# A change to a kernel

A Trainium2 kernel in raw Bass. Each change is traced through the code before it is run; then its result is given, and at the end why.

## The inputs

From the reference program:

~~~python
kernel_name = 'mk_vit_tower_cls_d1_tok_img512_r4_04ffef'
~~~

The reference program's inputs, by name, type and shape:

~~~text
x: float32 [64, 2, 104, 104]
cls_tok: float32 [1, 1, 128]
L0_tok_gamma: float32 [10, 104, 104]
L0_tok_beta: float32 [10, 104, 104]
L0_tok_W: float32 [128, 10, 8, 8]
L0_tok_b: float32 [128]
L0_attn_x_mark_enc: float32 [32, 128, 4]
L0_attn_x_dec: float32 [32, 64, 128]
L0_attn_x_mark_dec: float32 [32, 64, 4]
L0_attn_edge_index: int32 [2, 1024]
L0_attn_W1: float32 [1, 4]
L0_attn_b1: float32 [4]
L0_attn_W2: float32 [4, 4]
L0_attn_b2: float32 [4]
L0_attn_Wp: float32 [128, 640]
L0_attn_bp: float32 [128]
L0_ffn_ln_g: float32 [128]
L0_ffn_ln_b: float32 [128]
L0_ffn_Wq: float32 [128, 128]
L0_ffn_Wk: float32 [128, 128]
L0_ffn_Wv: float32 [128, 128]
L0_ffn_Wo: float32 [128, 128]
L0_ffn_qn_g: float32 [64]
L0_ffn_kn_g: float32 [64]
L0_ffn_gate_W: float32 [128, 8]
L0_ffn_gate_b: float32 [8]
L0_ffn_W1: float32 [8, 128, 512]
L0_ffn_b1: float32 [8, 512]
L0_ffn_W2: float32 [8, 512, 128]
L0_ffn_b2: float32 [8, 128]
~~~

## The kernel

This version passes the check below. Parts that the changes do not touch are left out, as marked.

~~~python
from contextlib import ExitStack
import concourse.bass as bass
from concourse import mybir
F32 = mybir.dt.float32
F16 = mybir.dt.float16
I32 = mybir.dt.int32
ALU = mybir.AluOpType
ACT = mybir.ActivationFunctionType
AX = mybir.AxisListType
B, C, S = 64, 2, 104
HP, PATCH = 4, 8
NP = S // PATCH
FRAME = S + 2 * HP
NG1 = FRAME // PATCH
SHIFTS = 5
D = 128
TOK = NP * NP + 1
NB = 4
G = B // NB
T = NB * TOK
TH = T // 2
QC = TOK // 2
TILES = T // QC
H, DH = 2, 64
E, FF = 8, 512
CH = FF // D
SLOTS = E * CH
GATE_PARTS = ((0, 1), (1, 4), (4, E))
LAG = 3
NHID, NPART = 3, 4
# ... lines 31 to 47 left out
           "roots2": 33, "cast": 34, "hx": 36, "hx_lo": 36}
QK_0 = {"q": 38, "sums_q": 40, "k": 40, "sums_k": 42, "root0": 44, "root1": 44, "root2": 44, "wide": 45,
        "cast": 46, "kn": 48}
FIRST_1 = {"fix0": 46, "fix1": 47, "fix2": 48, "fix3": 49, "mean": 50, "dev": 52, "sq": 53, "var": 54, "root0": 56,
# ... lines 52 to 65 stand in the diff
KP = C * PATCH * PATCH
R1, R0 = 4, 3
COL_B1, COL_TB, COL_BP, COL_LNG, COL_LNB, COL_CLS, COL_QN, COL_KN = 0, 32, 33, 34, 35, 36, 37, 38
PACK_A = {"gamma": SHIFTS * NP * NP, "conv_w": SHIFTS * D}
PACK_B = {"beta": SHIFTS * NP * NP, "cols": 39, "scal": 28, "wp": 5 * D, "wv": D, "wo": D,
          "wqk": 2 * D, "gate_w": E, "gate_b": E, "b2": E}
def vit_tower(nc, first1, first0, cells1, cells0, pack_a, pack_b, edge, w1, w2, out):
    with ExitStack() as ctx:
        def sb(name, shape, dt=F32):
            return ctx.enter_context(nc.sbuf_tensor(name, shape, dt))
        def sem(name):
            return ctx.enter_context(nc.semaphore(name))
        bank = [ctx.enter_context(nc.psum_tensor(f"pair{i}", [128, 2, 512], F32)) for i in range(4)]
        hid_ps = bank[0:2]
        eo_ps = bank[2]
        fr_ps = bank[3]
# ... lines 82 to 91 left out
        for name, layout in (("pack_a", PACK_A), ("pack_b", PACK_B)):
            whole = sb(name + "_sb", [128, sum(layout.values())])
# ... lines 94 to 98 left out
        gam, conv_w, beta, cols, scal = (packs[n] for n in ("gamma", "conv_w", "beta", "cols", "scal"))
        wp_t, wv_s, wo_s, wqk_s = (packs[n] for n in ("wp", "wv", "wo", "wqk"))
# ... lines 101 to 114 left out
        adj_h, adj_l, plain_h, plain_l = (sb(n, [128, D], F16) for n in ("adj_h", "adj_l", "plain_h", "plain_l"))
        gcn_m = sb("gcn_m", [128, 4 * D])
        gcn_c = sb("gcn_c", [128, 1])
        wqk_h, wqk_l = (sb(n, [128, 2 * D], F16) for n in ("wqk_h", "wqk_l"))
        wv_h, wv_l = (sb(n, [128, D], F16) for n in ("wv_h", "wv_l"))
# ... lines 120 to 142 left out
        def take(n, whole=area):
# ... lines 144 to 179 left out
        N1, N0 = NG1 * BZ, NP * BZ
        sum_x, sum_sq, rim_x, rim_sq = (take(N1) for _ in range(4))
        sq1 = [take(N1) for _ in range(2)]
        row1 = [take(N1) for _ in range(R1)]
        row0 = [take(N0) for _ in range(R0)]
        xg = [take(N0) for _ in range(XG)]
        assert at[0] <= AREA, at[0]
# ... lines 187 to 193 stand in the diff
        all1_in, all0_in, mul_a, shift_a, conv_a, tok_a, sums_a, edge_step, rim_step = map(
            sem, ("all1_in", "all0_in", "mul_a", "shift_a", "conv_a", "tok_a", "sums_a", "edge_step", "rim_step"))
        part_step, part_ps, img_step = ([sem(f"{n}{k}") for k in "az"] for n in ("part_step", "part_ps", "img_step"))
        shift_done = sem("shift_done")
        pe_prep, act_prep, dve_prep, pool_prep = map(sem, ("pe_prep", "act_prep", "dve_prep", "pool_prep"))
        stat_step, mul_done = map(sem, ("stat_step", "mul_done"))
        conv_done, tok_done = map(sem, ("conv_done", "tok_done"))
        mean_ps, dev_ready, sq_ready, var_ps = map(sem, ("mean_ps", "dev_ready", "sq_ready", "var_ps"))
        var_out, root_ready, root_step, root_cast = (
            {kind: sem(f"{n}_{kind}") for kind in ROOTS}
            for n in ("var_out", "root_ready", "root_step", "root_cast"))
        tokh_ready, tokl_ready, xn_ready, xnh_ready, xnl_ready = map(
            sem, ("tokh_ready", "tokl_ready", "xn_ready", "xnh_ready", "xnl_ready"))
        g_ps, h1_ready, gcn_ps, h2_ready = map(sem, ("g_ps", "h1_ready", "gcn_ps", "h2_ready"))
        mean2_ps, dev2_ready, sq2_ready, var2_ps = map(sem, ("mean2_ps", "dev2_ready", "sq2_ready", "var2_ps"))
        hx_ready, hxh_ready, hxl_ready, split_step = map(sem, ("hx_ready", "hxh_ready", "hxl_ready", "split_step"))
# ... lines 210 to 218 left out
        gate_in = [sem(f"gate_in{n}") for n in range(len(GATE_PARTS))]
        hid_ps_ready, hid_ready, hhi_act, hhi_dve = map(sem, ("hid_ps_ready", "hid_ready", "hhi_act", "hhi_dve"))
        hlo_ready, chunk_used, tmp_ready = map(sem, ("hlo_ready", "chunk_used", "tmp_ready"))
        half_used, half_ready, base_done, out_done = map(sem, ("half_used", "half_ready", "base_done", "out_done"))
        PREP_PE, PREP_ACT, PREP_DVE = 8, 7, 22
# ... lines 224 to 230 left out
        def score_ps_at(b):
            return hid_ps[b // 2][0:QC, :, (b % 2) * 3 * QC:(b % 2 + 1) * 3 * QC]
        def hi_on_act(slot):
            return slot % CH > 0
        def his(g, slot):
            return g * (SLOTS - E) + len([n for n in range(slot) if hi_on_act(n)])
        def steps_in(slots, slot):
# ... lines 238 to 245 stand in the diff
        @block.sync
        def _(sp):
# ... lines 248 to 254 stand in the diff
                if p >= R0:
                    sp.wait_ge(mul_done, SHIFTS * (p - R0 + 1))
                sp.dma_start(row0[p % R0], cells0[p]).then_inc(row0_in[p % R0], 16)
            def weights(e):
                if e >= 2:
                    sp.wait_ge(wlo_done, 2 * (e - 1))
                for k, w in enumerate((w1, w2)):
                    sp.dma_start(staged[e][k], w[:, e * FF:(e + 1) * FF]).then_inc(w_in[e], 16)
            sp.dma_start(all0, first0).then_inc(all0_in, 16)
            sp.dma_start(all1, first1).then_inc(all1_in, 16)
            sp.dma_start(packs["pack_b"][:, :], pack_b).then_inc(pack_b_in, 16)
# ... lines 266 to 271 stand in the diff
                if p == W_ROW:
                    sp.wait_ge(pe_prep, PREP_PE)
                    sp.wait_ge(dve_prep, PREP_DVE)
                    weights(0)
# ... lines 276 to 278 left out
            def gates(g, later=True):
                sp.wait_ge(gt_ready, g + 1)
                sp.dma_start(gate_dram, gt_t[:, :]).then_inc(gate_out, 16)
                sp.wait_ge(gate_out, 16 * (g + 1))
                if later:
                    sp.wait_ge(tmp_ready, g * E)
                for n, (e0, e1) in enumerate(GATE_PARTS):
                    sp.dma_start(gbc[:, e0 * T:e1 * T], gate_dram[e0 * TILES:e1 * TILES, :].rearrange("r q -> (r q)")
                                 .partition_broadcast(128)).then_inc(gate_in[n], 16)
# ... lines 288 to 301 left out
        def _(pool):
# ... lines 303 to 309 left out
            for n, v in enumerate((EPS_TOK, EPS_LN, EPS_LN * EPS_LN, EPS_L2)):
# ... lines 311 to 317 left out
            pool.affine_select(out=mask[:, :], in_=mask[:, :], compare_op=ALU.is_ge, fill=MASKED,
                               base=0, pattern=[[-1, QC]], channel_multiplier=1).then_inc(pool_prep, 1)
            pool.memset(mean_16[:, :], 1.0 / D).then_inc(pool_prep, 1)
            pool.wait_ge(pool_prep, 15)
# ... lines 322 to 336 stand in the diff
            def split(e):
                pool.wait_ge(w_in[e], 32)
                for k, (hi, lo) in enumerate(((w1h, w1l), (w2h, w2l))):
                    w, src = slice(e * FF, (e + 1) * FF), staged[e][k]
# ... lines 341 to 349 stand in the diff
                    pool.wait_ge(tmp_ready, g * E + e + 1)
                    if e == 0:
                        pool.wait_ge(base_done, 16 * (g + 1))
                    if e or later:
                        pool.wait_ge(out_done, 16 * (g * E + e))
                    if g == 0 and e + 4 < E:
                        split(e + 4)
                    pool.dma_start(out[:, g * T:(g + 1) * T], tmp[e % 2], accum_op=ALU.add).then_inc(out_done, 16)
                    if e == 1 and ahead:
                        tokens_lo(g + 2)
            for g in range(G):
                weigh(g, later=g > 0, ahead=g < G - 2)
        @block.scalar
        def _(act):
            act.dma_start(edge_i[:, :], edge).then_inc(edge_in, 16)
            act.dma_start(packs["pack_a"][:, :], pack_a).then_inc(pack_a_in, 16)
            def prep_evac(p):
# ... lines 367 to 374 left out
                if p == 4:
                    act.wait_ge(pe_prep, 4)
                    nc.scalar.activation(adj, hid_ps[0][:, 0, 0:128], ACT.Copy).then_inc(act_prep, 1)
                if p == 5:
                    act.wait_ge(pe_prep, 6)
                    nc.scalar.activation(gcn_c[:, :], hid_ps[0][:, 0, 128:129], ACT.Identity,
                                         bias=col(COL_BP)).then_inc(act_prep, 1)
                if p == 6:
                    act.wait_ge(pe_prep, 8)
                    nc.scalar.activation(att_b[:, 0:3], hid_ps[0][:, 0, 256:259], ACT.Copy).then_inc(act_prep, 1)
                    act.wait_ge(dve_prep, PREP_DVE)
                    nc.scalar.activation(att_b[:, 3:4], hid_ps[0][:, 0, 256:257], ACT.Identity,
                                         scale=gq[:, 1:2]).then_inc(act_prep, 1)
            def squares(a):
                act.wait_ge(row1_in[a % R1], 16 * (a // R1 + 1))
                if a == 0:
                    nc.scalar.activation(sum_sq, row1[0], ACT.Square).then_inc(xsq_done, 1)
# ... lines 392 to 398 stand in the diff
                for n, func in enumerate((ACT.Copy, ACT.Square)):
                    for b in range(BA):
                        if n:
                            act.wait_ge(sums_a, b + 1)
                        nc.scalar.activation(junk[b], all1.rearrange("p (c b) -> p b c", b=BA)[:, b, :], func,
                                             accum_out=stats[0][:, n * BA + b:n * BA + b + 1]).then_inc(sums_a, 1)
            def tokens_first(c):
                r0, r1 = CHUNKS[c]
                act.wait_ge(conv_a, c + 1)
                dst = ht[:, 0:BA * TOK].rearrange("p (b t) -> p t b", t=TOK)[:, 1 + r0 * NP:1 + r1 * NP, :]
                nc.scalar.activation(dst, chunk_ps(c).rearrange("p (j b) -> p j b", b=BA), ACT.Copy).then_inc(tok_a, 1)
            def tokens_out(p, j):
# ... lines 411 to 417 stand in the diff
                                     bias=eps[0:QC, at:at + 1], scale=scale).then_inc(var_out[kind], 1)
            def early(g, step):
                if step == "tok_hi":
                    act.wait_ge(fixed, NB * (g + 1))
                    nc.scalar.activation(two(part_h), tokens(g), ACT.Copy).then_inc(tokh_ready, 1)
# ... lines 423 to 427 left out
                if step[:4] == "relu":
                    c = int(step[4])
                    act.wait_ge(g_ps, g + 1)
                    nc.scalar.activation(two(h1[:, c * T:(c + 1) * T]), halves(fr_ps), ACT.Relu,
                                         bias=scal[:, 4 + c:5 + c], scale=scal[:, c:c + 1]).then_inc(h1_ready, 1)
# ... lines 433 to 478 left out
            def attention(g, later, ahead):
                for b in range(NB):
                    values_evac(g, b, later)
                for b in range(NB):
                    exps(g, b)
                nc.scalar.activation(primer[:, :], eps[0:1, 0:1], ACT.Gelu_apprx_tanh)
                o_evac(g, 0)
                y_evac(g, 0)
                o_evac(g, 1)
                y_evac(g, 1)
                if ahead:
                    graph(g + 1, "sq2")
                act.wait_ge(lg_step, 3 * (g + 1))
                nc.scalar.activation(lge[:, :], lg[:, :], ACT.Tanh, scale=0.5).then_inc(lge_ready, 1)
# ... lines 493 to 523 left out
            sums_first()
            act.wait_ge(pack_b_in, 16)
            nc.scalar.activation(ht[:, :].rearrange("p (b t) -> p t b", t=TOK)[:, 0, :],
                                 col(COL_CLS).broadcast_to([128, B]), ACT.Copy).then_inc(tok_a, 1)
# ... lines 528 to 538 stand in the diff
                        tokens_out(p, j)
                if n in ACT_PREP:
# ... lines 541 to 551 stand in the diff
            ffn(G - 2, False)
            attention(G - 1, True, False)
            for slot in range(SLOTS):
                experts(G - 1, slot)
        @block.tensor
        def _(pe):
            mm, tr = nc.tensor.matmul, nc.tensor.transpose
            def prepare(p):
                if p == 1:
# ... lines 561 to 563 left out
                    for n, src in enumerate((gam, beta)):
                        for s in range(SHIFTS):
                            last = mm(hid_ps[0][:, n, 0:NP * NP], conv_w[:, s * D:(s + 1) * D],
                                      src[:, s * NP * NP:(s + 1) * NP * NP], start=(s == 0), stop=(s == SHIFTS - 1))
# ... lines 568 to 579 left out
                if p == 4:
                    pe.wait_ge(act_prep, 4)
                    mm(hid_ps[1][:, 0, :], adj, wp_t[:, D:5 * D], start=True, stop=True).then_inc(pe_prep, 1)
                    for k in range(4):
                        last = mm(hid_ps[0][:, 0, D:D + 1], wp_t[:, (k + 1) * D:(k + 2) * D], scal[:, 24 + k:25 + k],
                                  start=(k == 0), stop=(k == 3))
                    last.then_inc(pe_prep, 1)
                if p == 5:
                    pe.wait_ge(act_prep, 5)
                    mm(hid_ps[0][:, 0, 2 * D:2 * D + 1], wqk_s[:, 0:D], col(COL_LNB), start=True, stop=True)
                    mm(hid_ps[0][:, 0, 2 * D + 1:2 * D + 2], wqk_s[:, D:2 * D], col(COL_LNB), start=True, stop=True).then_inc(pe_prep, 1)
                    mm(hid_ps[0][:, 0, 2 * D + 2:2 * D + 3], wv_s, col(COL_LNB), start=True, stop=True).then_inc(pe_prep, 1)
            def conv_first():
                for shift in range(SHIFTS):
                    pe.wait_ge(mul_a, shift + 1)
                    for c, (r0, r1) in enumerate(CHUNKS):
                        last = mm(chunk_ps(c), conv_w[:, shift * D:(shift + 1) * D],
                                  ag[shift % 2][:, r0 * NP * BA:r1 * NP * BA],
                                  start=(shift == 0), stop=(shift == SHIFTS - 1))
                        if shift == SHIFTS - 1:
                            last.then_inc(conv_a, 1)
                    if shift < SHIFTS - 1:
                        last.then_inc(shift_a, 1)
            def conv(n):
                p, shift = divmod(n, SHIFTS)
                pe.wait_ge(mul_done, n + 1)
# ... lines 606 to 614 stand in the diff
                if shift < SHIFTS - 1:
                    last.then_inc(shift_done, 1)
            def image_stats(part, n, ps):
                pe.wait_ge(part_step[part], 3)
                mm(ps, count_m[:, :], stats[part][:, 0:2 * n], start=True, stop=True).then_inc(part_ps[part], 1)
            def both(lhs, rhs, start=True, stop=True):
                for j in range(2):
                    last = mm(fr_ps[:, j, 0:TH], lhs, rhs[:, j, :], start=start, stop=stop)
                return last
# ... lines 624 to 627 left out
            def means(src):
                for t in range(TILES):
                    last = mm(fr_ps[0:QC, 0, t:t + 1], src[:, t * QC:(t + 1) * QC], mean_m[:, 0:1],
                              start=True, stop=True)
                return last
            def cast_roots(g, kind):
# ... lines 634 to 637 left out
                for t in range(TILES):
# ... lines 639 to 643 left out
                    last = tr(fr_ps[:, t // NB, (t % NB) * QC:(t % NB + 1) * QC], rows, ident[0:QC, 0:QC])
                last.then_inc(root_cast[kind], 1)
            def early(g, step, later=True):
# ... lines 647 to 651 left out
                if step == "mean" and later:
# ... lines 653 to 660 left out
                    cast_roots(g, "ln1")
                if step == "edges":
                    pe.wait_ge(split_step, 2)
                    pe.wait_ge(xnl_ready, g + 1)
# ... lines 665 to 671 stand in the diff
                    last = both(gcn_m[:, step * D:(step + 1) * D], two(h1[:, step * T:(step + 1) * T]),
                                start=False, stop=(step == 3))
                    if step == 3:
                        last.then_inc(gcn_ps, 1)
# ... lines 676 to 683 left out
            def of_hx(c):
                both(wqk_h[:, c:c + D], two(xh_h), stop=False)
                both(wqk_h[:, c:c + D], two(xh_l), start=False, stop=False)
                return both(wqk_l[:, c:c + D], two(xh_h), start=False)
            def queries_keys(g, step):
                def sums(n, src):
                    for t in range(TILES):
                        c = SUMS_AT + 2 * (n * TILES + t)
                        last = mm(fr_ps[0:QC, 0, c:c + 2], src[:, t * QC:(t + 1) * QC],
# ... lines 693 to 697 left out
                if step == "sums_q":
                    pe.wait_ge(ss_ready, 2 * g + 1)
                    pe.wait_ge(q_ready, g + 1)
                    sums(0, sqq)
                if step == "k":
                    of_hx(D).then_inc(k_ps, 1)
                if step == "sums_k":
                    pe.wait_ge(k_ready, g + 1)
                    pe.wait_ge(ss_ready, 2 * (g + 1))
                    sums(1, sqk).then_inc(ss_ps, 1)
                if step == "cast":
                    cast_roots(g, "qk")
            def values(g, b, later):
                if b == 0 and later:
# ... lines 712 to 717 stand in the diff
                        last = mm(hid_ps[b // 2][0:QC, b % 2, k * D:(k + 1) * D],
                                  x_part[:, t * QC:(t + 1) * QC], w_part[:, :], start=(n == 0), stop=(n == 2))
                last.then_inc(vp_ps, 1)
            def scores(g, m):
# ... lines 722 to 724 left out
                for b in (2 * m, 2 * m + 1):
                    ps = score_ps_at(b)
                    for c in range(2):
                        w = (c + 1) * QC
                        for h in range(H):
                            p = slice(h * DH, (h + 1) * DH)
                            mm(ps[:, h, c * QC:c * QC + w], qs[p, (2 * b + c) * QC:(2 * b + c + 1) * QC],
                               kb[p, b * TOK:b * TOK + w], start=(b == 2 * m and c == 0), stop=False)
                for h in range(H):
                    corners = hid_ps[m][0:QC, h, 0:2 * 3 * QC].rearrange("p (i j n) -> p i j n", i=2, j=3)[:, :, 0:3:2, :]
                    last = mm(corners, identb[:, :], mask[:, :].unsqueeze(1).unsqueeze(1).broadcast_to([QC, 2, 2, QC]),
                              start=False, stop=True)
                last.then_inc(score_ps, 1)
            def turn_probs(g, b, later):
# ... lines 739 to 743 left out
                for n in range(3 * H):
                    last = tr(eo_ps[0:QC, b % 2, n * QC:(n + 1) * QC],
                              probs[:, b * SCORE + n * QC:b * SCORE + (n + 1) * QC], ident[0:QC, 0:QC])
                last.then_inc(pt_ps, 1)
            def weigh(g, b):
                pe.wait_ge(pt_ready, g * NB + b + 1)
                for k in range(2):
                    for h in range(H):
# ... lines 752 to 754 left out
                        last = mm(hid_ps[0][h * DH:(h + 1) * DH, b // 2, y0 + k * QC:y0 + TOK], vp[:, v0:v0 + DH],
# ... lines 756 to 764 left out
            def attention(g, later, ahead):
                def graph_of(*steps):
                    if ahead:
                        for step in steps:
                            graph(g + 1, step)
                for b in range(LAG if later else 0, NB):
                    values(g, b, later)
                scores(g, 0)
                graph_of("plain", 0)
                scores(g, 1)
                graph_of(1, 2)
                turn_probs(g, 0, later)
                turn_probs(g, 1, later)
                graph_of(3)
                weigh(g, 0)
                turn_probs(g, 2, later)
                weigh(g, 1)
                turn_probs(g, 3, later)
                weigh(g, 2)
                project(g, 0)
                weigh(g, 3)
                graph_of("mean2")
                project(g, 1)
                pe.wait_ge(pt_ready, NB * (g + 1))
                for t in range(TILES):
                    if t % NB == 0:
                        pe.wait_ge(y_ready, 2 * g + t // NB + 1)
                    last = mm(eo_ps[0:QC, 0, t * E:(t + 1) * E], y32[:, t * QC:(t + 1) * QC], gate_ws,
                              start=True, stop=True)
                last.then_inc(logit_ps, 1)
            def experts_in(g, slot):
# ... lines 796 to 803 left out
                for j in range(2):
                    if slot == 0:
                        pe.wait_ge(yl_ready, 2 * g + j + 1)
                    for i, (lhs, rhs) in enumerate(((w1h, yh), (w1h, yl), (w1l, yh))):
                        last = mm(hid_ps[slot % 2][:, j, 0:TH], lhs[:, w], rhs[:, j * TH:(j + 1) * TH],
                                  start=(i == 0), stop=(i == 2))
                last.then_inc(hid_ps_ready, 1)
            def experts_out(g, m):
# ... lines 812 to 820 left out
                for j in range(2):
                    if j and m and m % CH == 0:
                        pe.wait_ge(tmp_ready, g * E + m // CH)
                    for i, (lhs, rhs) in enumerate(((w2h, hh[m % NPART]), (w2h, hl[m % NPART]), (w2l, hh[m % NPART]))):
                        last = mm(eo_ps[:, j, 0:TH], lhs[:, w], rhs[:, j * TH:(j + 1) * TH],
# ... lines 826 to 846 left out
            def chain(n):
# ... lines 848 to 853 left out
                for step in steps_in(FIRST_1, n):
                    early(1, step, later=False)
            conv_first()
            prepare(1)
            for n in range(POINTS):
                conv(n)
                if n == 1:
                    pe.wait_ge(tok_a, 1 + len(CHUNKS))
                    image_stats(0, BA, fr_ps[:, 0, 0:2 * BA])
                chain(n)
                if n in PE_PREP:
# ... lines 865 to 873 stand in the diff
            ffn(G - 2, False)
            attention(G - 1, True, False)
            for slot in range(SLOTS + LAG):
                if slot < SLOTS:
# ... lines 878 to 883 left out
        def _(dve):
            v = nc.vector
            def prepare(p):
# ... lines 887 to 894 left out
                if p == 1:
                    dve.wait_ge(pe_prep, 2)
                    v.tensor_reduce(deg[:, 0:1], hid_ps[1][:, 0, 0:D], AX.X, ALU.add).then_inc(dve_prep, 1)
                if p == 2:
                    dve.wait_ge(act_prep, 3)
                    v.reciprocal(deg[:, 2:3], deg[:, 1:2]).then_inc(dve_prep, 1)
                    dve.wait_ge(dve_prep, 2)
                    v.tensor_scalar(adj_n, hid_ps[1][:, 0, 0:D], deg[:, 2:3], None, ALU.mult).then_inc(dve_prep, 1)
                if p == 3:
                    dve.wait_ge(pe_prep, 3)
                    v.tensor_scalar(adj_t[:, :], hid_ps[1][:, 1, 0:D], deg[:, 2:3], None, ALU.mult).then_inc(dve_prep, 1)
                    dve.wait_ge(dve_prep, 4)
# ... lines 907 to 915 stand in the diff
                            if k == 0:
                                v.tensor_scalar(dst, src, w, None, ALU.mult).then_inc(dve_prep, 1)
# ... lines 918 to 939 stand in the diff
                cells = all1.rearrange("p (i j b) -> p i j b", i=NG1, b=BA)
                centre = all0.rearrange("p (i j b) -> p i j b", i=NP, b=BA)
                for shift, (src, r, c) in enumerate(((centre, 0, 0), (cells, 1, 0), (cells, 1, 1), (cells, 0, 0), (cells, 0, 1))):
                    if shift == 1:
                        dve.wait_ge(all1_in, 16)
                    if shift >= 2:
                        dve.wait_ge(shift_a, shift - 1)
                    gv = gam_v[:, shift].unsqueeze(3).broadcast_to([128, NP, NP, BA])
                    v.tensor_tensor(ag[shift % 2].rearrange("p (i j b) -> p i j b", i=NP, b=BA),
                                    src[:, r:r + NP, c:c + NP, :], gv, ALU.mult).then_inc(mul_a, 1)
            def sums_first():
                cells = all1.rearrange("p (i j b) -> p i j b", i=NG1, b=BA)
                rim = edge_a.rearrange("p (n k c b) -> p n k c b", n=2, k=4, b=BA)
                side, corners, rims = (stats[0][:, k * BA:(k + 2) * BA].rearrange("p (n b) -> p n b", n=2) for k in (2, 4, 6))
                whole = stats[0][:, 0:2 * BA]
                v.tensor_copy(rim[:, 0, 0:2], cells[:, 0:NG1:NP, :, :]).then_inc(edge_step, 1)
                v.tensor_copy(rim[:, 0, 2:4], cells[:, :, 0:NG1:NP, :].rearrange("p i k b -> p k i b")).then_inc(edge_step, 1)
                dve.wait_ge(edge_step, 2)
                half = 4 * NG1 * BA
                v.tensor_tensor(edge_a[:, half:], edge_a[:, 0:half], edge_a[:, 0:half], ALU.mult).then_inc(edge_step, 1)
                dve.wait_ge(edge_step, 3)
                v.tensor_reduce(rims, edge_a.rearrange("p (n c b) -> p n b c", n=2, b=BA), AX.X, ALU.add).then_inc(edge_step, 1)
                v.tensor_tensor(side, rim[:, :, 0, 0, :], rim[:, :, 0, NP, :], ALU.add).then_inc(edge_step, 1)
                v.tensor_tensor(corners, rim[:, :, 1, 0, :], rim[:, :, 1, NP, :], ALU.add).then_inc(edge_step, 1)
                dve.wait_ge(edge_step, 6)
                v.tensor_tensor(side, side, corners, ALU.add).then_inc(part_step[0], 1)
                dve.wait_ge(part_step[0], 1)
                v.scalar_tensor_tensor(side, rims, -2.0, side, ALU.mult, ALU.add).then_inc(part_step[0], 1)
# ... lines 968 to 983 stand in the diff
                v.scalar_tensor_tensor(side_sums, side_sums, -2.0, rims, ALU.mult, ALU.add).then_inc(part_step[1], 1)
                dve.wait_ge(part_step[1], 2)
                v.scalar_tensor_tensor(stat[:, 0:2 * BZ], sums, 5.0, side_sums, ALU.mult, ALU.add).then_inc(part_step[1], 1)
            def image_factors(part, n, b0, ps):
                mean, var, root, half = (stats[part][:, (k + 2) * n:(k + 3) * n] for k in range(4))
                scale, shift, step = img[:, b0:b0 + n], img[:, B + b0:B + b0 + n], img_step[part]
                dve.wait_ge(part_ps[part], 1)
                v.tensor_copy(mean, ps[:, 0:n]).then_inc(step, 1)
                dve.wait_ge(step, 1)
                v.tensor_tensor(half, mean, mean, ALU.mult).then_inc(step, 1)
                dve.wait_ge(step, 2)
                v.tensor_tensor(var, ps[:, n:2 * n], half, ALU.subtract).then_inc(step, 1)
                dve.wait_ge(step, 3)
                v.tensor_scalar(var, var, EPS_TOK, None, ALU.add).then_inc(step, 1)
                dve.wait_ge(step, 4)
                v.tensor_scalar(root.bitcast(I32), var.bitcast(I32), -0.5, float(RSQRT_SEED),
                                ALU.mult, ALU.add).then_inc(step, 1)
                for k in range(3):
                    dve.wait_ge(step, 5 + 3 * k)
                    v.scalar_tensor_tensor(half, root, -0.5, root, ALU.mult, ALU.mult).then_inc(step, 1)
                    dve.wait_ge(step, 6 + 3 * k)
                    v.tensor_tensor(half, half, var, ALU.mult).then_inc(step, 1)
                    dve.wait_ge(step, 7 + 3 * k)
                    v.scalar_tensor_tensor(scale if k == 2 else root, half, 1.5, root, ALU.add, ALU.mult).then_inc(step, 1)
                dve.wait_ge(step, 14)
                v.scalar_tensor_tensor(shift, mean, -1.0, scale, ALU.mult, ALU.mult).then_inc(step, 1)
            def gammas(n):
                p, shift = divmod(n, SHIFTS)
                upper, lower = row1[p % R1], row1[(p + 1) % R1]
                src, c0 = ((row0[p % R0], 0), (lower, 0), (lower, 1), (upper, 0), (upper, 1))[shift]
# ... lines 1014 to 1019 left out
                if n >= XG:
                    q, last = divmod(n - XG, SHIFTS)
# ... lines 1022 to 1101 left out
            def normalise(g, b):
# ... lines 1103 to 1105 left out
                for c in range(2):
                    for h in range(H):
# ... lines 1108 to 1110 left out
                        last = v.tensor_scalar(p, p, rs[:, n:n + 1], None, ALU.mult)
# ... lines 1112 to 1123 left out
            def attention(g, later, ahead):
                maxima(g, 0)
                maxima(g, 1)
                normalise(g, 0)
                normalise(g, 1)
                turned(g, 0)
                normalise(g, 2)
                turned(g, 1)
                normalise(g, 3)
                if ahead:
                    graph(g + 1, "h2")
                turned(g, 2)
                turned(g, 3)
                y_parts(g, 0)
                if ahead:
                    graph(g + 1, "dev2")
                y_parts(g, 1)
                dve.wait_ge(logit_ps, g + 1)
                lg3 = lg[:, :].rearrange("p (t e) -> p t e", e=E)
                v.tensor_tensor(lg3, eo_ps[0:QC, 0, 0:TILES * E].rearrange("p (t e) -> p t e", e=E),
                                gate_bs.unsqueeze(1).broadcast_to([QC, TILES, E]), ALU.add).then_inc(lg_step, 1)
                dve.wait_ge(lg_step, 3 * g + 1)
                v.tensor_reduce(gm[:, 0:TILES], lg3, AX.X, ALU.max).then_inc(lg_step, 1)
                dve.wait_ge(lg_step, 3 * g + 2)
                v.tensor_tensor(lg3, lg3, gm[:, 0:TILES].unsqueeze(2).broadcast_to([QC, TILES, E]),
                                ALU.subtract).then_inc(lg_step, 1)
                dve.wait_ge(lge_ready, g + 1)
                lge3 = lge[:, :].rearrange("p (t e) -> p t e", e=E)
                v.tensor_scalar(lg[:, :], lge[:, :], -1.0, 1.0, ALU.mult, ALU.add).then_inc(gate_step, 1)
                dve.wait_ge(gate_step, 6 * g + 1)
                v.reciprocal(lg[:, :], lg[:, :]).then_inc(gate_step, 1)
                dve.wait_ge(gate_step, 6 * g + 2)
                v.scalar_tensor_tensor(lge[:, :], lge[:, :], 1.0, lg[:, :], ALU.add, ALU.mult).then_inc(gate_step, 1)
                dve.wait_ge(gate_step, 6 * g + 3)
                v.tensor_reduce(gm[:, TILES:2 * TILES], lge3, AX.X, ALU.add).then_inc(gate_step, 1)
                dve.wait_ge(gate_step, 6 * g + 4)
                v.reciprocal(gm[:, 0:TILES], gm[:, TILES:2 * TILES]).then_inc(gate_step, 1)
                dve.wait_ge(gate_step, 6 * g + 5)
                v.tensor_tensor(gts[:, :].rearrange("p (e t) -> p t e", e=E), lge3,
                                gm[:, 0:TILES].unsqueeze(2).broadcast_to([QC, TILES, E]),
                                ALU.mult).then_inc(gate_step, 1)
            def gates(g, step, later):
                if step == "turned":
                    dve.wait_ge(gt_ps, g + 1)
                    if later:
                        dve.wait_ge(gate_out, 16 * g)
                    v.tensor_copy(gt_t[:, :], eo_ps[0:E * TILES, 0, 0:QC]).then_inc(gt_ready, 1)
# ... lines 1171 to 1188 stand in the diff
                    if j:
                        dve.wait_ge(chunk_used, g * SLOTS + (e + 1) * CH)
                    v.scalar_tensor_tensor(tmp[e % 2][:, j * TH:(j + 1) * TH], eo_ps[:, j, 0:TH], b2_s[:, e:e + 1],
                                           gbc[:, e * T + j * TH:e * T + (j + 1) * TH], ALU.add, ALU.mult).then_inc(done, 1)
            def expert_slot(g, slot, later):
                if slot >= LAG and (slot - LAG) % CH == CH - 1:
                    weigh(g, (slot - LAG) // CH, later)
                if slot < SLOTS:
                    experts(g, slot)
            def ffn(g, successor=True, ahead=True, later=True):
                for slot in range(SLOTS + LAG):
                    expert_slot(g, slot, later)
                    for step in steps_in(GATE_SLOTS, slot):
                        gates(g, step, later)
# ... lines 1203 to 1210 left out
            def chain(n):
                for step in steps_in(FIRST_0, n):
                    if step == "tail":
                        image_factors(0, BA, 0, fr_ps[:, 0, 0:2 * BA])
                        dve.wait_ge(img_step[0], 15)
                        dve.wait_ge(tok_a, 1 + len(CHUNKS))
                        dve.wait_ge(act_prep, 2)
# ... lines 1218 to 1223 left out
                for step in steps_in(FIRST_1, n):
                    early(1, step)
            prepare(0)
            gammas_first()
# ... lines 1228 to 1245 stand in the diff
                ffn(g - 1)
                attention(g, True, True)
            ffn(G - 2, ahead=False)
            attention(G - 1, True, False)
# ... lines 1250 to 1295 left out
~~~

## The check

Each version is built for the chip and then run in the instruction-level simulator with its race detector on. The run must end, and the outputs must be finite and agree with the reference within bounds. A version can fail by a data race, a semaphore race, a deadlock, NaN or inf, wrong values, a read of memory that it has not written, or a refusal by the build. The simulator fills memory that was never written with NaN and refuses most reads of bytes that still belong to an earlier tile.

## Change 1, to the kernel above

~~~diff
--- before.py
+++ after.py
@@ -52,14 +52,17 @@
            "root1": 56, "root2": 56, "cast": 57, "xn": 59, "xn_lo": 59, "edges": 61, "relu0": 62, "relu1": 62,
            "relu2": 62, "relu3": 62}
 RSQRT_SEED = 0x5F3759DF
-W_ROW = 8
+W_ROW = 6
+W_SPLIT = (9, 11)
 BA = 2 * NB
 BZ = B - BA
 CHUNKS = ((0, 4), (4, 7), (7, 10), (10, NP))
 CELLS = ((0, 7), (7, NP))
 XG = 6
+ALONE = 4
 PE_PREP = {7: 2, 10: 3, 14: 4, 19: 5}
-DVE_PREP = {4: 1, 6: 2, 9: 3, 17: 5}
+DVE_PREP = {4: 1, 6: 2, 9: 3, 17: 5, 18: 6, 20: 7, 25: 8, 28: 9}
+DVE_SUMS = {60: 0, 61: 1, 62: 2, 63: 3, 64: 4}
 ACT_PREP = {3: 3, 11: 4, 15: 5, 20: 6}
 MASKED = -1e30
 COUNT = C * SHIFTS * S * S
@@ -187,7 +190,7 @@
         consts_ready, pack_a_in, pack_b_in, edge_in = map(sem, ("consts_ready", "pack_a_in", "pack_b_in", "edge_in"))
         row1_in = [sem(f"row1_in{k}") for k in range(R1)]
         row0_in = [sem(f"row0_in{k}") for k in range(R0)]
-        xsum_done, xsq_done, sqsum_done = map(sem, ("xsum_done", "xsq_done", "sqsum_done"))
+        xrow_in, xsum_done, xsq_done, sqsum_done = map(sem, ("xrow_in", "xsum_done", "xsq_done", "sqsum_done"))
         fix_step, fixed = map(sem, ("fix_step", "fixed"))
         whi_done, wlo_done, oh_step = map(sem, ("whi_done", "wlo_done", "oh_step"))
         w_in = [sem(f"w_in{e}") for e in range(E)]
@@ -238,8 +241,9 @@
             return [step for step, n in slots.items() if n == slot]
         def chunk_ps(c):
             return (eo_ps, fr_ps)[c // 2][:, c % 2, 0:(CHUNKS[c][1] - CHUNKS[c][0]) * NP * BA]
-        def cells_ps(j):
-            return eo_ps[:, j, 0:(CELLS[j][1] - CELLS[j][0]) * BZ]
+        def cells_ps(p, j):
+            pair = hid_ps[0] if p > ALONE and p % 2 else eo_ps
+            return pair[:, j, 0:(CELLS[j][1] - CELLS[j][0]) * BZ]
         POINTS = NP * SHIFTS
         LATE = range(POINTS, POINTS + 20)
         block = ctx.enter_context(nc.Block())
@@ -248,7 +252,6 @@
             def load1(a):
                 if a >= R1:
                     sp.wait_ge(mul_done, SHIFTS * (a - R1 + 1))
-                    sp.wait_ge(xsum_done, a - R1 + 2)
                     sp.wait_ge(xsq_done, a - R1 + 2)
                 sp.dma_start(row1[a % R1], cells1[a]).then_inc(row1_in[a % R1], 16)
             def load0(p):
@@ -266,6 +269,8 @@
             load0(0)
             load1(1)
             load1(0)
+            for dst in (sum_x, rim_x):
+                sp.dma_start(dst, cells1[0]).then_inc(xrow_in, 16)
             for p in range(1, NP):
                 load1(p + 1)
                 load0(p)
@@ -322,15 +327,6 @@
             pool.tensor_copy(ident16[:, :], ident[:, :]).then_inc(pool_prep, 1)
             pool.wait_ge(pool_prep, 16)
             pool.tensor_copy(identb[:, :], ident[0:QC, 0:QC]).then_inc(consts_ready, 1)
-            for a in range(NG1):
-                pool.wait_ge(row1_in[a % R1], 16 * (a // R1 + 1))
-                if a == 0:
-                    pool.tensor_copy(sum_x, row1[0]).then_inc(xsum_done, 1)
-                    pool.tensor_copy(rim_x, row1[0]).then_inc(xsum_done, 1)
-                else:
-                    pool.wait_ge(xsum_done, a + 1)
-                    pool.tensor_tensor(sum_x, sum_x, row1[a % R1], ALU.add).then_inc(xsum_done, 1)
-            pool.tensor_tensor(rim_x, rim_x, row1[NP % R1], ALU.add).then_inc(xsum_done, 1)
             def tokens_lo(g):
                 pool.wait_ge(tokh_ready, g - 1)
                 pool.tensor_tensor(two(part_l), tokens(g), two(part_h), ALU.subtract).then_inc(tokl_ready, 1)
@@ -341,9 +337,26 @@
                     pool.tensor_copy(hi[:, w], src).then_inc(whi_done, 1)
                     pool.wait_ge(whi_done, 2 * e + k + 1)
                     pool.tensor_tensor(lo[:, w], src, hi[:, w], ALU.subtract).then_inc(wlo_done, 1)
-            pool.wait_ge(part_step[0], 3)
-            pool.wait_ge(conv_a, len(CHUNKS))
-            for e in range(4):
+            for a in range(1, NG1):
+                if a == 1:
+                    pool.wait_ge(xrow_in, 32)
+                else:
+                    pool.wait_ge(xsum_done, 16 * (a - 1))
+                pool.dma_start(sum_x, cells1[a], accum_op=ALU.add).then_inc(xsum_done, 16)
+                if a == NP:
+                    pool.dma_start(rim_x, cells1[a], accum_op=ALU.add).then_inc(rim_step, 16)
+                pool.wait_ge(xsq_done, a + 2)
+                if a > 1:
+                    pool.wait_ge(sqsum_done, 16 * (a - 1))
+                pool.dma_start(sum_sq, sq1[a % 2], accum_op=ALU.add).then_inc(sqsum_done, 16)
+                if a == NP:
+                    pool.dma_start(rim_sq, sq1[a % 2], accum_op=ALU.add).then_inc(rim_step, 16)
+                if a in W_SPLIT:
+                    if a == W_SPLIT[0]:
+                        pool.wait_ge(part_step[0], 3)
+                        pool.wait_ge(conv_a, len(CHUNKS))
+                    split(W_SPLIT.index(a))
+            for e in range(len(W_SPLIT), 4):
                 split(e)
             def weigh(g, later=True, ahead=True):
                 for e in range(E):
@@ -392,7 +405,7 @@
                     nc.scalar.activation(rim_sq, row1[0], ACT.Square).then_inc(xsq_done, 1)
                     return
                 if a >= 3:
-                    act.wait_ge(sqsum_done, a - 2)
+                    act.wait_ge(sqsum_done, 16 * (a - 2))
                 nc.scalar.activation(sq1[a % 2], row1[a % R1], ACT.Square).then_inc(xsq_done, 1)
             def sums_first():
                 act.wait_ge(all1_in, 16)
@@ -411,7 +424,7 @@
                 act.wait_ge(conv_done, 2 * p + j + 1)
                 t0, t1 = (1 + p * NP + c for c in CELLS[j])
                 dst = ht[:, BA * TOK:].rearrange("p (b t) -> p t b", t=TOK)[:, t0:t1, :]
-                nc.scalar.activation(dst, cells_ps(j).rearrange("p (j b) -> p j b", b=BZ), ACT.Copy).then_inc(tok_done, 1)
+                nc.scalar.activation(dst, cells_ps(p, j).rearrange("p (j b) -> p j b", b=BZ), ACT.Copy).then_inc(tok_done, 1)
             def var_evac(g, kind, ready, n, scale, at, first=0):
                 act.wait_ge(ready, g + 1)
                 nc.scalar.activation(root_in[:, ROOTS[kind]], fr_ps[0:QC, 0, first:first + n], ACT.Identity,
@@ -528,11 +541,12 @@
             for c in range(len(CHUNKS)):
                 tokens_first(c)
             squares(0)
+            squares(1)
             prep_evac(2)
             for n in range(POINTS):
                 p, shift = divmod(n, SHIFTS)
-                if shift == 0:
-                    squares(p + 1)
+                if shift == 0 and p + 2 < NG1:
+                    squares(p + 2)
                 chain(n)
                 if shift == SHIFTS - 1:
                     for j in range(2):
@@ -541,11 +555,9 @@
                     prep_evac(ACT_PREP[n])
             for n in LATE:
                 chain(n)
-            act.wait_ge(xsum_done, NG1 + 2)
-            act.wait_ge(sqsum_done, NG1)
             act.wait_ge(mul_done, POINTS)
+            act.wait_ge(stat_step, 8)
             attention(0, False, True)
-            act.wait_ge(stat_step, 8)
             with act.Fori(1, G - 1) as g:
                 ffn(g - 1, True)
                 attention(g, True, True)
@@ -606,9 +618,13 @@
                 for j, (c0, c1) in enumerate(CELLS):
                     if shift == 0 and p == 0:
                         pe.wait_ge(tok_a, 1 + 2)
-                    if shift == 0 and p:
+                    if shift == 0 and 0 < p <= ALONE:
                         pe.wait_ge(tok_done, 2 * (p - 1) + j + 1)
-                    last = mm(cells_ps(j), conv_w[:, shift * D:(shift + 1) * D], xg[n % XG][:, c0 * BZ:c1 * BZ],
+                    if shift == 0 and p == ALONE + 1:
+                        pe.wait_ge(act_prep, PREP_ACT)
+                    if shift == 0 and p > ALONE + 1:
+                        pe.wait_ge(tok_done, 2 * (p - 2) + j + 1)
+                    last = mm(cells_ps(p, j), conv_w[:, shift * D:(shift + 1) * D], xg[n % XG][:, c0 * BZ:c1 * BZ],
                               start=(shift == 0), stop=(shift == SHIFTS - 1))
                     if shift == SHIFTS - 1:
                         last.then_inc(conv_done, 1)
@@ -665,7 +681,7 @@
                     of_xn(adj_h[:, :], adj_l[:, :]).then_inc(g_ps, 1)
             def graph(g, step):
                 if step == "plain":
-                    pe.wait_ge(split_step, 8)
+                    pe.wait_ge(split_step, 4)
                     pe.wait_ge(h1_ready, 4 * (g + 1))
                     of_xn(plain_h[:, :], plain_l[:, :], stop=False)
                 if step in range(4):
@@ -712,6 +728,8 @@
                     pe.wait_ge(hhi_act, his(g, 0) - 1)
                 if b == 2 and later:
                     pe.wait_ge(hhi_act, his(g, 0))
+                if b == 3 and not later:
+                    pe.wait_ge(img_step[1], 3)
                 for k in range(2):
                     t = 2 * b + k
                     for n, (x_part, w_part) in enumerate(((xh_h, wv_h), (xh_l, wv_h), (xh_h, wv_l))):
@@ -865,9 +883,9 @@
                     prepare(PE_PREP[n])
             for n in LATE:
                 chain(n)
+            image_stats(1, BZ, hid_ps[1][:, 1, 0:2 * BZ])
+            pe.wait_ge(tok_done, 2 * NP - 2)
             attention(0, False, True)
-            pe.wait_ge(dev2_ready, 2)
-            image_stats(1, BZ, fr_ps[:, 1, 0:2 * BZ])
             with pe.Fori(1, G - 1) as g:
                 ffn(g - 1, True)
                 attention(g, True, True)
@@ -907,9 +925,9 @@
                     v.tensor_copy(adj_h[:, :], adj_t[:, :]).then_inc(split_step, 1)
                     dve.wait_ge(split_step, 1)
                     v.tensor_tensor(adj_l[:, :], adj_t[:, :], adj_h[:, :], ALU.subtract).then_inc(split_step, 1)
-                if p == 5:
+                if p in (5, 6):
                     dve.wait_ge(pe_prep, 5)
-                    for k in range(4):
+                    for k in (2 * p - 10, 2 * p - 9):
                         src = hid_ps[1][:, 0, k * D:(k + 1) * D]
                         for c in range(4):
                             dst, w = gcn_m[:, c * D:(c + 1) * D], scal[:, 8 + 4 * c + k:9 + 4 * c + k]
@@ -918,22 +936,16 @@
                             else:
                                 dve.wait_ge(dve_prep, 4 + 4 * (k - 1) + c + 1)
                                 v.scalar_tensor_tensor(dst, src, w, dst, ALU.mult, ALU.add).then_inc(dve_prep, 1)
-                    for n, (src, hi, lo) in enumerate((
-                            (wqk_s, wqk_h, wqk_l), (wv_s, wv_h, wv_l), (wp_t[:, 0:D], plain_h, plain_l))):
-                        v.tensor_copy(hi[:, :], src).then_inc(split_step, 1)
-                        dve.wait_ge(split_step, 2 * n + 3)
-                        v.tensor_tensor(lo[:, :], src, hi[:, :], ALU.subtract).then_inc(split_step, 1)
+                if p in (7, 8, 9):
+                    src, hi, lo = ((wp_t[:, 0:D], plain_h, plain_l), (wqk_s, wqk_h, wqk_l), (wv_s, wv_h, wv_l))[p - 7]
+                    v.tensor_copy(hi[:, :], src).then_inc(split_step, 1)
+                    dve.wait_ge(split_step, 2 * p - 11)
+                    v.tensor_tensor(lo[:, :], src, hi[:, :], ALU.subtract).then_inc(split_step, 1)
+                if p == 7:
                     v.tensor_scalar(gq[:, 0:1], col(COL_QN), float(DH) ** 0.5, None, ALU.mult).then_inc(dve_prep, 1)
                     dve.wait_ge(dve_prep, 21)
                     v.tensor_tensor(gq[:, 1:2], gq[:, 0:1], col(COL_KN), ALU.mult).then_inc(dve_prep, 1)
             gam_v = gam.rearrange("p (s i j) -> p s i j", s=SHIFTS, i=NP)
-            def square_sum(a):
-                dve.wait_ge(xsq_done, a + 2)
-                if a >= 2:
-                    dve.wait_ge(sqsum_done, a - 1)
-                v.tensor_tensor(sum_sq, sum_sq, sq1[a % 2], ALU.add).then_inc(sqsum_done, 1)
-                if a == NP:
-                    v.tensor_tensor(rim_sq, rim_sq, sq1[a % 2], ALU.add).then_inc(sqsum_done, 1)
             def gammas_first():
                 dve.wait_ge(pack_a_in, 16)
                 dve.wait_ge(all0_in, 16)
@@ -968,16 +980,22 @@
                 dve.wait_ge(part_step[0], 2)
                 dve.wait_ge(sums_a, 2 * BA)
                 v.scalar_tensor_tensor(whole, whole, 5.0, stats[0][:, 2 * BA:4 * BA], ALU.mult, ALU.add).then_inc(part_step[0], 1)
-            def sums_rest():
+            def sums_rest(k):
                 stat = stats[1]
-                dve.wait_ge(xsum_done, NG1 + 2)
-                dve.wait_ge(sqsum_done, NG1)
-                sums, rims, side_sums, side_rims = (stat[:, k * 2 * BZ:(k + 1) * 2 * BZ] for k in (1, 2, 3, 0))
-                for n, (whole, rim) in enumerate(((sum_x, rim_x), (sum_sq, rim_sq))):
-                    for a, full, side in ((whole, sums, side_sums), (rim, rims, side_rims)):
-                        v.tensor_reduce(full[:, n * BZ:(n + 1) * BZ], a.rearrange("p (c b) -> p b c", b=BZ),
-                                        AX.X, ALU.add).then_inc(stat_step, 1)
-                        v.tensor_tensor(side[:, n * BZ:(n + 1) * BZ], a[:, 0:BZ], a[:, N1 - BZ:N1], ALU.add).then_inc(stat_step, 1)
+                sums, rims, side_sums, side_rims = (stat[:, n * 2 * BZ:(n + 1) * 2 * BZ] for n in (1, 2, 3, 0))
+                if k < 4:
+                    if k == 0:
+                        dve.wait_ge(xsum_done, 16 * NP)
+                    if k == 1:
+                        dve.wait_ge(sqsum_done, 16 * NP)
+                    if k == 2:
+                        dve.wait_ge(rim_step, 32)
+                    n, a = k % 2, (sum_x, sum_sq, rim_x, rim_sq)[k]
+                    full, side = (sums, side_sums) if k < 2 else (rims, side_rims)
+                    v.tensor_reduce(full[:, n * BZ:(n + 1) * BZ], a.rearrange("p (c b) -> p b c", b=BZ),
+                                    AX.X, ALU.add).then_inc(stat_step, 1)
+                    v.tensor_tensor(side[:, n * BZ:(n + 1) * BZ], a[:, 0:BZ], a[:, N1 - BZ:N1], ALU.add).then_inc(stat_step, 1)
+                    return
                 dve.wait_ge(stat_step, 8)
                 v.scalar_tensor_tensor(rims, rims, -2.0, side_rims, ALU.mult, ALU.add).then_inc(part_step[1], 1)
                 dve.wait_ge(part_step[1], 1)
@@ -1171,18 +1189,19 @@
             def experts(g, slot):
                 n = g * SLOTS + slot
                 dve.wait_ge(hid_ready, n + 1)
-                if slot >= NPART:
-                    dve.wait_ge(chunk_used, n - NPART + 1)
                 if hi_on_act(slot):
                     dve.wait_ge(hhi_act, his(g, slot + 1))
                 else:
+                    if slot >= NPART:
+                        dve.wait_ge(chunk_used, n - NPART + 1)
                     v.tensor_copy(hh[slot % NPART], hid[slot % NHID]).then_inc(hhi_dve, 1)
                     dve.wait_ge(hhi_dve, g * E + slot // CH + 1)
                 v.tensor_tensor(hl[slot % NPART], hid[slot % NHID], hh[slot % NPART], ALU.subtract).then_inc(hlo_ready, 1)
             def weigh(g, e, later):
                 dve.wait_ge(half_used, g * E + e + 1)
-                part = [n for n, (e0, e1) in enumerate(GATE_PARTS) if e0 <= e < e1][0]
-                dve.wait_ge(gate_in[part], 16 * (g + 1))
+                for n, (e0, e1) in enumerate(GATE_PARTS):
+                    if e == e0:
+                        dve.wait_ge(gate_in[n], 16 * (g + 1))
                 if e >= 2 or later:
                     dve.wait_ge(out_done, 16 * (g * E + e - 1))
                 for j, done in enumerate((half_ready, tmp_ready)):
@@ -1228,18 +1247,17 @@
             sums_first()
             for n in range(POINTS):
                 gammas(n)
-                if n % SHIFTS == SHIFTS - 1:
-                    square_sum(n // SHIFTS + 1)
                 chain(n)
                 if n in DVE_PREP:
                     prepare(DVE_PREP[n])
+                if n in DVE_SUMS:
+                    sums_rest(DVE_SUMS[n])
             for n in LATE:
                 chain(n)
-            sums_rest()
+            image_factors(1, BZ, BA, hid_ps[1][:, 1, 0:2 * BZ])
             attention(0, False, True)
+            dve.wait_ge(img_step[1], 15)
             dve.wait_ge(tok_done, 2 * NP)
-            image_factors(1, BZ, BA, fr_ps[:, 1, 0:2 * BZ])
-            dve.wait_ge(img_step[1], 15)
             ffn(0, later=False)
             attention(1, True, True)
             with dve.Fori(2, G - 1) as g:
~~~

### Trace

1. Hunks in order.
   - Constants: `W_ROW` 8→6, `W_SPLIT`, `ALONE`, longer `DVE_PREP`, new `DVE_SUMS`.
   - Semaphore `xrow_in` is added.
   - `cells_ps(p, j)` alternates `eo_ps` and `hid_ps[0]`.
   - SP: `load1` loses its `xsum_done` wait; two DMAs fill `sum_x` and `rim_x`.
   - Pool: adds on the engine become accumulating DMAs, and splits 0 and 1 move into that loop.
   - ACT: `squares` runs one row further ahead; `stat_step` 8 moves before attention.
   - PE: waits for the two pairs, "plain" waits 4, `values` gets an `img_step[1]` wait, `image_stats(1)` goes to `hid_ps[1][:, 1]`.
   - DVE: prepare is cut up, `square_sum` is gone, `sums_rest(k)` is spread over n=60..64, `image_factors(1)` runs before attention, and waits in `experts` and `weigh` are thinned.

2. Sizes: FRAME=112, NG1=14, NP=13, POINTS=65, BZ=56, N1=784. The Pool loop runs a=1..13.

3. Are the `sum_x` accumulates ordered? SP's two fills give `xrow_in` 32, and a=1 waits for 32. a=2 waits `xsum_done` 16, a=13 waits 192, and the total is 208 = 16*NP, which DVE awaits at n=60. Each accumulate follows full completion of the one before, as the Trainium skill's DMA page requires for accumulating DMAs on the same bytes. `rim_x` has one accumulate, after its fill.

4. Squares: `squares(0)` writes `sum_sq` and `rim_sq`, so `xsq_done` is 2; `squares(a)` makes it a+2. Pool waits a+2, then `sqsum_done` 16*(a-1). Reuse of `sq1[a % 2]` waits 16*(a-2): a=3 needs DMA 1 complete, a=13 needs DMA 11. At a=13 two DMAs read `sq1[1]`, and nothing writes it before the area is reused. `rim_step` gets 16 from each rim DMA, and 32 is the full sum, so no partial count can satisfy that wait. The accumulates are float32 and issued from Pool, where DMA accumulation is legal.

5. Row buffers: `row1` is now read by DVE and ACT only. `load1(a)` waits `mul_done` 5(a-3) and `xsq_done` a-2, which is exactly `squares(a-4)`. The dropped Pool wait guarded a reader that no longer exists.

6. Can the run-ahead deadlock? ACT at p wants `row1[p+2]`, loaded in SP's turn p+1 with `mul_done` 5(p-1): available. SP's p=6 turn has loaded rows 7 and 6 (`mul_done` 20), then needs `pe_prep` 8 (PE n=19) and `dve_prep` 22 (DVE n=20). DVE n=20 uses row0 4, already loaded. ACT's n=20 evacuation waits the same 22. No cycle. ACT p=6 needs row 8, after that block, which is satisfied by n=20.

7. Pool at a=9 waits `w_in[0]`, issued at SP p=6. At a=11 it waits `w_in[1]`, whose issue is left out. SP's last row load needs `mul_done` 50 and `xsq_done` 11, so SP's printed row loads do not depend on a=11. `squares(11)` needs `sqsum_done` 16*9, issued before split 0 in that trip. DVE n=60 needs `squares(12)` (ACT n=50) for the last x-sum, and k=1, 2 need `squares(13)` (ACT n=55); neither leans on DVE n≥60.

8. `dve_prep`: 4 before; p=5 with k=0,1 reaches 12; p=6 reaches 20; p=7 gives 21 and 22. The waits 4+4(k-1)+c+1 hit the preceding write of each `dst`. Both halves read `hid_ps[1][:, 0]`, which the conv pairs leave alone.

9. `split_step`: adj 1,2; p=7 waits 3 and ends at 4; p=8 waits 5; p=9 waits 7. "plain" now waits 4, and the plain pair is indeed first. Who guards `wqk_h` and `wv_h`? They end at DVE n=28, while `QK_0` puts q at 38 after hx at 36. The waits of that step are left out. `values` b=3 waits `img_step[1]`, but b=0 precedes it; it comes after PE's `image_stats`, which waits `part_step[1]` 3 from DVE n=64, later than n=28 on the same queue. That also closes wv.

10. Does `dve_prep` 22 still license `weights(0)`? It used to imply all three splits; now it implies only plain, with wqk and wv read at n=25 and 28. If `staged[0]` overlaid `wqk_s` or `wv_s` this would race. The definition of `staged` is left out; the printed lines show no such overlay. The `wp_t` reads are over by 22, since plain precedes `gq`.

11. Pairs: p=0..4 use eo, 5, 7, 9, 11 use `hid_ps[0]`, 6, 8, 10, 12 use eo. p=5 waits `act_prep` 7, the last evacuation of `hid_ps[0]`. p=6 waits `tok_done` 9/10, which is p=4. p=7 waits 11/12, which is p=5. Each half is 392 or 336 floats, inside one bank. From p=1 on PE refills each half, a bank of its own, only after a wait for ACT's last read of that half (`tok_done`, or `act_prep` 7 at p=5), so the two never use one bank at once. Before attention(0), `tok_done` 24 covers p=11; eo of p=12 is rewritten by `turn_probs`, downstream of ACT's exps, which follow `tokens_out(12)`.

12. `hid_ps[1][:, 1]`: `image_stats(1)` writes 112 columns. DVE reads it at img steps 1 and 3, and `values` b=3, the first write there, waits 3. b=2 uses the other bank. DVE reaches `image_factors(1)` before attention, PE reaches its matmul before attention: no cycle. The removed `dev2_ready` wait protected `fr_ps[:, 1]`, no longer used for this.

13. `sums_rest`: k=0..3 give (sum_x,0), (sum_sq,1), (rim_x,0), (rim_sq,1) into sums/rims as before, 8 increments; k=4 waits 8. k=2 awaits `rim_step` 32. Area reuse: ACT waits `mul_done` 65 and `stat_step` 8, which follow all the DMAs. `image_factors` overwrites `stats[1]` only after `part_ps[1]`.

14. Early split at a=9 keeps `part_step[0]` 3 and `conv_a` 4, the explicit guards of the first-half buffers. Where `w1h` lives is left out.

15. `experts`: on ACT slots the `chunk_used` wait disappears before DVE writes `hl`. It then relies on `hhi_act`, and ACT must have waited for PE's use of the same `hh[slot % NPART]` slot before overwriting it; ACT's line is left out. `weigh`: e=0, 1, 4 wait parts 0, 1, 2, and the later e follow on DVE in order, so gate data is present.

16. Weighing: no printed line yields a fault. The riskiest new access is the chain of accumulating DMAs, closed by `pool.wait_ge(xsum_done, 16 * (a - 1))` and its `sqsum_done` twin. The remaining doubt is the unseen placement of `staged` against `wqk_s` and `wv_s`, which would show as a data race. The forecast is a pass.

Verdict before the run: it passes the check (chance of passing: 76 in 100).

### Result

The version passed the check. It also gave the right result on a Trainium2 chip.

## Why change 1 passed

A near version failed with a data race:

~~~text
PsumBankConflict: PSUM bank conflict (core 0): PE WRITE(pair3) and the earlier DVE READ(pair3) both use PSUM bank 7, partitions 0-31, and nothing orders them: the earlier instruction is DVE instruction #225 and engine PE is only synchronized with DVE instructions through #222.
Prior Instruction I-4782 : DVE TensorTensor wait:S[img_stepz]>=2 out=[dt.float32@statz_set+168:[[560, 128], [1, 56]]] in=[dt.float32@pair3_set+568:[[1024, 128], [1, 56]], dt.float32@statz_set+280:[[560, 128], [1, 56]]] op=AluOpType.subtract  update:S[img_stepz]++1
[cut]
~~~

From that version to this one:

~~~diff
--- before.py
+++ after.py
@@ -729,4 +729,6 @@
                 if b == 2 and later:
                     pe.wait_ge(hhi_act, his(g, 0))
+                if b == 3 and not later:
+                    pe.wait_ge(img_step[1], 3)
                 for k in range(2):
                     t = 2 * b + k
@@ -882,7 +884,6 @@
             for n in LATE:
                 chain(n)
-            pe.wait_ge(h1_ready, 8)
-            image_stats(1, BZ, fr_ps[:, 1, 0:2 * BZ])
-            pe.wait_ge(tok_done, 2 * NP)
+            image_stats(1, BZ, hid_ps[1][:, 1, 0:2 * BZ])
+            pe.wait_ge(tok_done, 2 * NP - 2)
             attention(0, False, True)
             with pe.Fori(1, G - 1) as g:
@@ -1254,8 +1255,8 @@
             for n in LATE:
                 chain(n)
-            dve.wait_ge(tok_done, 2 * NP)
-            image_factors(1, BZ, BA, fr_ps[:, 1, 0:2 * BZ])
+            image_factors(1, BZ, BA, hid_ps[1][:, 1, 0:2 * BZ])
             attention(0, False, True)
             dve.wait_ge(img_step[1], 15)
+            dve.wait_ge(tok_done, 2 * NP)
             ffn(0, later=False)
             attention(1, True, True)
~~~

The place most easily broken is the PSUM bank holding the second image statistics. PE now issues `image_stats(1, BZ, hid_ps[1][:, 1, 0:2 * BZ])`. DVE reads that bank twice in `image_factors`: in the copy that raises `img_step[1]` to 1 and in the subtract that raises it to 3. PE's next write there is `values` b=3, since b=2 uses `hid_ps[1][:, 0]`. It is held by `pe.wait_ge(img_step[1], 3)`. Both engines reach the statistics before `attention(0, False, True)`, so the wait closes no cycle.

The near version kept the statistics in `fr_ps[:, 1]`, which is pair3, bank 7. Its message names the subtract, waiting for `img_stepz` 2 and reading at offset 568 = 512 + 56. PE was synchronized only through DVE #222, and the read was #225. The PE write is not identified; likely it is graph "plain" for group 1, whose `both` writes `fr_ps` in both banks and whose printed waits (`split_step`, `h1_ready`) do not cover `img_step`.

The rule comes from the message and from the Trainium skill's PSUM page: two engines on one bank and quadrant must be ordered. The fix moves the bank and adds the wait. The bank without the wait was not run.

The trace in hindsight. The forecast was right. Step 12 decided it: the first rewrite of `hid_ps[1][:, 1]` is `values` b=3, the two reads end at step 3, and 2 * 56 = 112 columns fit one bank. Step 16 ranked the DMA accumulate chain as riskiest, while the near run broke at the statistics bank. Steps 7 (issue of `weights(1)`), 9 (the waits before step "q"), 10 (placement of `staged`), 14 (home of `w1h`) and 15 (ACT's wait before writing `hh`) rested on left-out lines. Step 11 also leaned on the left-out waits of `turn_probs`. The pass settles these doubts for the simulator; the separate chip run gave the right result, which shows no ordering by itself.

To carry over. When a PSUM result is moved to a point where its reader overlaps later matmuls, find the next PE write to that same bank and check that what it waits for covers the last read, not just the first.
